# A change to a kernel

A Trainium2 kernel in raw Bass for eight cores. Each change is traced through the code before it is run; then its result is given, and at the end why.

## The inputs

From the reference program:

~~~python
kernel_name = 'mk_hybrid_d2_jaxref_r8_1127d9'
~~~

The reference program's inputs, by name, type and shape, before any split over the cores:

~~~text
L0_attn_a_resid_pre: float32 [8, 256, 256]
L0_attn_a_Wq: float32 [2048, 256]
L0_attn_a_Wk: float32 [2048, 256]
L0_attn_a_Wv: float32 [2048, 256]
L0_attn_a_Wo: float32 [256, 2048]
L0_attn_b_attn_norm_w: float32 [256]
L0_attn_b_Wq: float32 [256, 256]
L0_attn_b_Wk: float32 [256, 256]
L0_attn_b_Wv: float32 [256, 256]
L0_attn_b_Wg: float32 [256, 256]
L0_attn_b_Wo: float32 [256, 256]
L0_attn_b_conv_wq: float32 [256, 4]
L0_attn_b_conv_wk: float32 [256, 4]
L0_attn_b_conv_wv: float32 [256, 4]
L0_attn_b_gnorm_w: float32 [32]
L0_attn_b_mlp_norm_w: float32 [256]
L0_attn_b_W_gate: float32 [256, 704]
L0_attn_b_W_down: float32 [352, 256]
L0_ffn_router_w: float32 [16, 256]
L0_ffn_w_gate: float32 [16, 256, 176]
L0_ffn_w_up: float32 [16, 256, 176]
L0_ffn_w_down: float32 [16, 176, 256]
L0_ffn_sh_gate: float32 [256, 704]
L0_ffn_sh_up: float32 [256, 704]
L0_ffn_sh_down: float32 [704, 256]
L0_ffn_sh_gate_w: float32 [256, 1]
L1_attn_a_Wq: float32 [2048, 256]
L1_attn_a_Wk: float32 [2048, 256]
L1_attn_a_Wv: float32 [2048, 256]
L1_attn_a_Wg: float32 [2048, 256]
L1_attn_a_Wo: float32 [256, 2048]
L1_attn_a_Ws1: float32 [16, 256]
L1_attn_a_Ws2: float32 [1024, 16]
L1_attn_a_bs2: float32 [1024]
L1_attn_a_g_norm_weight: float32 [128]
L1_attn_b_norm_w: float32 [256]
L1_attn_b_select_proj_w: float32 [256, 256]
L1_attn_b_select_proj_b: float32 [256]
L1_attn_b_select_gate: float32 [256]
L1_attn_b_x_proj_w: float32 [384, 256]
L1_attn_b_dt_proj_w: float32 [256, 128]
L1_attn_b_dt_proj_b: float32 [256]
L1_attn_b_A_log: float32 [256, 128]
L1_attn_b_D_param: float32 [256]
L1_attn_b_out_proj_w: float32 [256, 256]
L1_ffn_gate_w: float32 [8, 256]
L1_ffn_w1: float32 [8, 176, 256]
L1_ffn_w2: float32 [8, 256, 176]
L1_ffn_w3: float32 [8, 176, 256]
L1_ffn_sw1: float32 [352, 256]
L1_ffn_sw2: float32 [256, 352]
L1_ffn_sw3: float32 [352, 256]
~~~

## The kernel

This version passes the check below. Parts that the changes do not touch are left out, as marked.

~~~python
from contextlib import ExitStack
import numpy as np
import concourse.bass as bass
from concourse import mybir
F32 = mybir.dt.float32
BF16 = mybir.dt.bfloat16
F32R = mybir.dt.float32r
ALU = mybir.AluOpType
ACT = mybir.ActivationFunctionType
AX = mybir.AxisListType.X
P = 128
CORES = 8
S, D = 256, 256
KC = D // P
CT = S // P
LN_EPS = 1e-5
CAUSAL = S + P
class Chain:
    def __init__(self, eng, sem):
        self.eng, self.sem, self.k = eng, sem, 0
    def mark(self, ins):
        ins.then_inc(self.sem, 1)
        self.k += 1
    def wait(self, carrier=None):
# ... lines 25 to 64 left out
class Shared:
    def __init__(self, nc, ctx, dram):
# ... lines 67 to 70 left out
        self.xT = sb("xT", [P, KC, S])
        self.bn = sb("bn", [P, CT, 6])
# ... lines 73 to 75 left out
        self.ident = sb("ident", [P, P])
        self.identb = sb("identb", [P, P], BF16)
        self.scratch, self.warm = sb("scratch", [P, 1]), sb("warm", [P, 1])
# ... lines 79 to 81 left out
        self.var_ready, self.rstd_ready, self.x_taken, self.normed, self.cleared = (
            ctx.enter_context(nc.semaphore(name)) for name in ("var_ready", "rstd_ready", "x_taken", "normed", "cleared"))
        self.norms = self.takes = self.clears = 0
        self.sems = [[]]
        self.chain = Chain(nc.vector, ctx.enter_context(nc.semaphore("own")))
# ... lines 87 to 101 left out
def dve_layer_norm(nc, sh, dve, chain, x, x_taken):
    if x is not None:
        for j in range(CT):
            chain.mark(nc.vector.bn_stats(sh.bn[:, j, :], x[:, j, :]))
    chain.wait(carrier=sh.scratch[:, :])
    for j in range(CT):
        chain.mark(nc.vector.bn_aggr(sh.moments[:, j, :], sh.bn[:, j, :]))
    chain.wait()
    nc.vector.tensor_scalar(sh.var_eps[:, :], sh.moments[:, :, 1], LN_EPS, None, ALU.add).then_inc(sh.var_ready, 1)
    if x_taken:
        dve.wait_ge(sh.x_taken, sh.takes)
    sh.norms += 1
    if sh.clears:
        dve.wait_ge(sh.cleared, sh.clears)
    dve.wait_ge(sh.rstd_ready, sh.norms)
    for j in range(CT):
        nc.vector.tensor_scalar(sh.xn[:, j, :], sh.x[:, j, :], sh.moments[:, j, 0:1], sh.rstd[:, j:j + 1],
                                ALU.subtract, ALU.mult).then_inc(sh.normed, 1)
def pe_residual(nc, sh, out):
    nc.tensor.matmul(out, sh.ident[:, :], sh.x[:, :, :], start=True, stop=False, skip_group_check=True)
def act_first_table(nc, sh):
    nc.scalar.activation(sh.warm[:, :], sh.minus_half[:, 0:1], ACT.Exp)
def act_finish(nc, sh, act, outs):
    act.wait_ge(sh.var_ready, sh.norms + 1)
    for x, out in outs:
        last = nc.scalar.activation(x, out, ACT.Copy)
    last.then_inc(sh.x_taken, 1)
    sh.takes += 1
# ... lines 130 to 133 left out
    nc.tensor.matmul(bank, highs[0], highs[1], start=start, stop=False, **kw)
    nc.tensor.matmul(bank, highs[0], lows[1], start=False, stop=False, **kw)
    return nc.tensor.matmul(bank, lows[0], highs[1], start=False, stop=stop, **kw)
# ... lines 137 to 139 left out
    for kc in range(KC):
# ... lines 141 to 146 left out
        for kc in range(KC):
# ... lines 148 to 150 left out
def pe_stay_busy(nc, sh, bank, products):
    source = sh.ident[:, :].rearrange("p (a t) -> p a t", a=1).broadcast_to([P, 4, P])
    for _ in range(products):
        nc.tensor.matmul(bank.rearrange(BANK4[len(bank.shape)], t=P), sh.ident[:, :], source, start=True, stop=True,
                         skip_group_check=True)
BANK4 = {2: "p (a t) -> p a t", 3: "p a (b t) -> p (a b) t"}
def load_stage(nc, sh, following):
    x_in, cleared = sh.sem("x_in"), sh.sem("ld_cleared")
    sh.ident_ready = sh.sem("ld_ident")
    block = sh.block
    @block.sync
    def _(sp):
# ... lines 163 to 165 left out
    def _(act):
# ... lines 167 to 169 left out
    def _(pool):
        nc.gpsimd.memset(sh.minus_half[:, :], -0.5).then_inc(cleared, 1)
        nc.gpsimd.memset(sh.ident[:, :], 0.0).then_inc(cleared, 1)
# ... lines 173 to 179 left out
    def _(dve):
# ... lines 181 to 188 left out
def l0_attention_block(nc, sh, loads, following):
# ... lines 190 to 205 left out
    with ExitStack() as ctx:
        sb = lambda name, shape, dt=F32: ctx.enter_context(nc.sbuf_tensor(f"a0_{name}", shape, dt))
        ps = lambda name, shape: ctx.enter_context(nc.psum_tensor(f"a0_{name}", shape, F32))
# ... lines 209 to 224 left out
        def _(sp):
# ... lines 226 to 233 left out
        def _(pe):
# ... lines 235 to 271 left out
            def values(h):
# ... lines 273 to 276 left out
                nc.tensor.matmul(zb[:, 0, :], v[:, h // 2 % 2, 0, h % 2, :], probsT[:, h % 2, 0:S], start=True, stop=False,
                                 skip_group_check=True)
                nc.tensor.matmul(zb[:, 0, P:S], v[:, h // 2 % 2, 1, h % 2, :], probsT[:, h % 2, S:CAUSAL], start=False, stop=True,
                                 skip_group_check=True).then_inc(z_done, 1)
# ... lines 281 to 316 left out
        def _(act):
            def high_qk(h):
# ... lines 319 to 321 left out
                nc.scalar.activation(w_h[:, h % SPLIT, 0:2, :], w[:, h % RING, 0:2, :], ACT.Copy).then_inc(qk_high, 1)
            def high_vo(h):
                if h >= SPLIT:
                    act.wait_ge(wo_done, h - SPLIT + 1)
                nc.scalar.activation(w_h[:, h % SPLIT, 2:4, :], w[:, h % RING, 2:4, :], ACT.Copy).then_inc(vo_high, 1)
            def take_qk(h):
# ... lines 328 to 330 left out
                nc.scalar.activation(q[:, h % 2, :], qkb[h % 2][:, 0, :], ACT.Copy, scale=SCALE).then_inc(q_ready, 1)
                nc.scalar.activation(k[:, h % 2, :], qkb[h % 2][:, 1, :], ACT.Copy).then_inc(k_ready, 1)
            def take_v(pair):
# ... lines 334 to 336 left out
                nc.scalar.activation(v[:, pair % 2, :, :, :], vb[pair % 2][:, :, :].rearrange("p j (a e) -> p j a e", a=2),
                                     ACT.Copy).then_inc(v_ready, 1)
# ... lines 339 to 348 left out
            for kc in range(KC):
                act.wait_ge(xT_banked, kc + 1)
                nc.scalar.activation(x_h[:, kc, :], qkb[kc][:, 0, :], ACT.Copy).then_inc(x_high, 1)
# ... lines 352 to 375 left out
        def _(pool):
# ... lines 377 to 398 left out
        def _(dve):
# ... lines 400 to 467 left out
def ffn_block(nc, sh, loads, following, table_next, tag, weights, experts, top, n_tiles, shared, gated):
# ... lines 469 to 471 left out
    BANKS, RING, SPLITS = 4, FFN_RING, 7
# ... lines 473 to 475 left out
    s = lambda name: sh.sem(f"{tag}_{name}")
# ... lines 477 to 484 left out
    with ExitStack() as ctx:
        sb = lambda name, shape, dt=F32: ctx.enter_context(nc.sbuf_tensor(f"{tag}_{name}", shape, dt))
        ps = lambda name, shape, dt=F32: ctx.enter_context(nc.psum_tensor(f"{tag}_{name}", shape, dt))
# ... lines 488 to 513 left out
        def _(sp):
# ... lines 515 to 526 left out
        def _(pe):
            def gate_up(t):
# ... lines 529 to 532 left out
                for a in range(2):
                    for kc in range(KC):
                        cols = slice((a * KC + kc) * P, (a * KC + kc + 1) * P)
# ... lines 536 to 544 left out
            def project(t):
# ... lines 546 to 549 left out
                for j in range(CT):
                    cols = slice(j * P, (j + 1) * P)
                    last = pe_three(nc, out[j][:, :], (hidden_h[:, t % HIDDEN, cols], w_h[:, t % SPLITS, GU:GU + D]),
                                    (hidden_l[:, t % HIDDEN, cols], w_l[:, t % SPLITS, GU:GU + D]),
                                    t in starts, t in ends, skip_group_check=True)
# ... lines 555 to 590 left out
        def _(act):
            def high(t):
# ... lines 593 to 595 left out
                nc.scalar.activation(w_h[:, t % SPLITS, :], w[:, t % RING, :], ACT.Copy).then_inc(w_high, 1)
# ... lines 597 to 601 left out
            def high_hidden(t):
# ... lines 603 to 605 left out
                nc.scalar.activation(hidden_h[:, t % HIDDEN, :], hidden(t), ACT.Copy).then_inc(hidden_high, 1)
# ... lines 607 to 609 left out
            nc.scalar.activation(sh.xT[:, 0, :], gu[0][:, 0, :], ACT.Copy).then_inc(xT_even, 1)
            nc.scalar.activation(x_h[:, 0, :], gu[0][:, 0, :], ACT.Copy).then_inc(x_high, 1)
            act.wait_ge(xT_odd, 1)
            nc.scalar.activation(x_h[:, 1, :], gu[1][:, 0, :], ACT.Copy).then_inc(x_high, 1)
# ... lines 614 to 616 left out
            nc.scalar.activation(exps[:, :, :], logit[:, :, :], ACT.Exp).then_inc(exps_done, 1)
# ... lines 618 to 638 left out
        def _(pool):
# ... lines 640 to 650 left out
        def _(dve):
# ... lines 652 to 701 left out
            nc.vector.tensor_copy(sh.xT[:, 1, :], gu[1][:, 0, :]).then_inc(xT_odd, 1)
# ... lines 703 to 720 left out
            for t in range(T):
# ... lines 722 to 725 left out
                if gated and t == SHARED - 1:
                    dve.wait_ge(down_done, SHARED)
                    for j in range(CT):
                        nc.vector.scalar_tensor_tensor(out=sh.x[:, j, :], in0=out[j][:, :], scalar=gate[:, j:j + 1],
                                                       in1=sh.x[:, j, :], op0=ALU.mult, op1=ALU.add).then_inc(shared_added, 1)
# ... lines 731 to 759 left out
    loads.cols, loads.cols_in = c(d["rt_cols"], [P, KC, 3 * RT_TAPS + 2])
# ... lines 761 to 769 left out
def retention_block(nc, sh, loads, following):
# ... lines 771 to 784 left out
    with ExitStack() as ctx:
        sb = lambda name, shape, dt=F32: ctx.enter_context(nc.sbuf_tensor(f"rt_{name}", shape, dt))
        ps = lambda name: ctx.enter_context(nc.psum_tensor(f"rt_{name}", [P, 2, 2 * S], F32))
        wqkvg, wo, w_gate, w_down = loads.wqkvg, loads.wo, loads.w_gate, loads.w_down
        swap, rope, decay, cols, gnw = loads.swap, loads.rope, loads.decay, loads.cols, loads.gnw
# ... lines 790 to 809 left out
        both = lambda bank: bank[:, :, 0:S]
        flat = lambda t: t.rearrange("p j e -> p (j e)")
        @block.sync
        def _(sp):
# ... lines 814 to 817 left out
        def _(pe):
# ... lines 819 to 862 left out
            def values(h):
                pe.wait_ge(a_ready, h + 1)
                m, i = divmod(h, HT)
                for kb in range(CT):
                    queries = (slice(0, S), slice(S, CAUSAL))[kb]
                    last = nc.tensor.matmul(E[:, m, kb * P:S], v[:, kb, m, i * P:(i + 1) * P], ad[:, h % 4, queries],
                                            start=i == 0 and kb == 0, stop=i == HT - 1 and kb == CT - 1,
                                            skip_group_check=True)
# ... lines 871 to 885 left out
            pe_stay_busy(nc, sh, E[:, 0, :], 6)
# ... lines 887 to 895 left out
            pe_stay_busy(nc, sh, E[:, 0, :], 3)
# ... lines 897 to 908 left out
            for j in range(CT):
                nc.tensor.matmul(E[:, j, 0:D], sh.ident[:, :], sh.x[:, j, :], start=True, stop=False, skip_group_check=True)
                nc.tensor.matmul(E[:, j, 0:D], sh.ident[:, :], hh[:, j, :], start=False, stop=False, skip_group_check=True)
            for t in range(MT):
                pe.wait_ge(hidden_ready, t + 1)
                for j in range(CT):
                    last = nc.tensor.matmul(E[:, j, 0:D], act_g[:, t, j * P:(j + 1) * P], w_down[:, t, :],
                                            start=False, stop=t == MT - 1, skip_group_check=True)
            last.then_inc(down_done, 1)
            pe_stay_busy(nc, sh, A[:, 0, :], 4)
        @block.scalar
        def _(act):
# ... lines 921 to 934 left out
            for kc in range(KC):
                last = nc.scalar.activation(sh.xT[:, kc, :], A[:, kc, 0:S], ACT.Copy, scale=cols[:, kc, 12:13])
            last.then_inc(xT_ready, 1)
            for a, bank in enumerate((Bk, C, E)):
                act.wait_ge(proj_done, a + 1)
                nc.scalar.activation(raw[:, a, :, TAPS - 1:TAPS - 1 + S], both(bank), ACT.Copy).then_inc(raw_ready, 1)
# ... lines 941 to 950 left out
            for m in range(KC):
                act.wait_ge(oT_done, m + 1)
                nc.scalar.activation(oT[:, m, :], E[:, m, 0:S], ACT.Copy).then_inc(oT_ready, 1)
# ... lines 954 to 956 left out
            nc.scalar.activation(featT[:, :, :], both(Bk), ACT.Copy).then_inc(turned_ready, 1)
# ... lines 958 to 960 left out
            for kc in range(KC):
                last = nc.scalar.activation(featT[:, kc, :], Bk[:, kc, 0:S], ACT.Copy, scale=cols[:, kc, 13:14])
# ... lines 963 to 967 left out
            act_finish(nc, sh, act, [(sh.x[:, :, :], both(E))])
        @block.gpsimd
        def _(pool):
# ... lines 971 to 976 left out
            for m in range(KC):
                for i in range(TAPS):
                    last = nc.gpsimd.tensor_scalar(taps[:, m, i, :], sh.ident[:, :], cols[:, m, 2 * TAPS + i:2 * TAPS + i + 1],
# ... lines 980 to 992 left out
        def _(dve):
            chain = sh.chain
            def mean_square(width, count):
                nc.vector.tensor_scalar(ms[:, 0:width], ms[:, 0:width] if width > CT else squares[:, :], 1.0 / count, EPS,
                                        ALU.mult, ALU.add).then_inc(ms_ready, 1)
# ... lines 998 to 1007 left out
            for a in range(2):
                dve.wait_ge(raw_ready, a + 1)
                for i in range(TAPS):
                    for m in range(KC):
                        tap = cols[:, m, a * TAPS + i:a * TAPS + i + 1]
# ... lines 1013 to 1015 left out
                        else:
                            ins = nc.vector.scalar_tensor_tensor(out=conv[:, a, m, :], in0=shifted, scalar=tap,
                                                                 in1=conv[:, a, m, :], op0=ALU.mult, op1=ALU.add)
                        if i < TAPS - 1:
                            chain.mark(ins)
# ... lines 1021 to 1023 left out
            for a, bank in enumerate((Bk, C)):
                dve.wait_ge(swap_done, a + 1)
                chain.link(nc.vector.tensor_tensor(sines[:, :, :], both(bank),
                                                   rope[:, 1, :].rearrange("p (a t) -> p a t", a=1).broadcast_to([P, KC, S]),
                                                   ALU.mult))
                dve.wait_ge(cosed, a + 1)
                nc.vector.tensor_tensor(flat(turned[:, a, :, :]), flat(turned[:, a, :, :]), flat(sines[:, :, :]),
                                        ALU.add).then_inc(rot_ready, 1)
# ... lines 1032 to 1038 left out
            chain.mark(nc.vector.tensor_tensor(gate[:, :, :], gate[:, :, :],
                                               gnw[:, :].rearrange("p (a e) -> p a e", a=1).broadcast_to([P, CT, D]), ALU.mult))
            dve.wait_ge(sq_done, 2)
            chain.link(nc.vector.tensor_reduce(ms[:, :], flat(square[:, :, :]).rearrange("p (g e) -> p g e", e=DK),
                                               AX, ALU.add))
# ... lines 1044 to 1046 left out
            nc.vector.tensor_tensor(
                flat(og[:, :, :]).rearrange("p (g e) -> p g e", e=DK), flat(og[:, :, :]).rearrange("p (g e) -> p g e", e=DK),
                rr[:, :].rearrange("p (g a) -> p g a", a=1).broadcast_to([P, CT * H, DK]), ALU.mult).then_inc(og_ready, 1)
            dve.wait_ge(wo_done, 1)
            nc.vector.tensor_tensor(hh[:, :, :], sh.xn[:, :, :], both(C), ALU.add).then_inc(h_ready, 1)
# ... lines 1052 to 1060 left out
            dve_layer_norm(nc, sh, dve, chain, both(E), True)
# ... lines 1062 to 1071 left out
def l1_attention_block(nc, sh, loads, following):
# ... lines 1073 to 1078 left out
    WV, WO, W_END = 2 * D, 4 * D, 5 * D
# ... lines 1080 to 1099 left out
    with ExitStack() as ctx:
        sb = lambda name, shape, dt=F32: ctx.enter_context(nc.sbuf_tensor(f"a1_{name}", shape, dt))
        ps = lambda name: ctx.enter_context(nc.psum_tensor(f"a1_{name}_bank", [P, 2 * S], F32))
# ... lines 1103 to 1138 left out
        def _(sp):
# ... lines 1140 to 1146 left out
        def _(pe):
            def project_qk(h):
# ... lines 1149 to 1151 left out
                for a_ in range(2):
                    for kc in range(KC):
                        cols = slice(a_ * D + kc * P, a_ * D + (kc + 1) * P)
                        last = pe_three(nc, pair[:, a_, :], (w_h[:, h % SPLIT, cols], x_h[:, kc, :]),
                                        (w_l[:, h % SPLIT, cols], x_l[:, kc, :]), kc == 0, kc == KC - 1)
                last.then_inc(qk_done, 1)
            def project_vg(h, j):
# ... lines 1159 to 1163 left out
                for kc in range(KC):
                    last = pe_three(nc, vg[:, j, :, :], (x_h[:, kc, tokens], both(w_h, kc)),
                                    (x_l[:, kc, tokens], both(w_l, kc)), kc == 0, kc == KC - 1,
                                    skip_group_check=True)
                if j == CT - 1:
                    last.then_inc(vg_done, 1)
            def slots(group, t):
                if group:
                    pe.wait_ge(ok_read, t + 1)
                for j in range(CT):
                    last = nc.tensor.matmul(slotb[:, j, :], low[:, j * P:(j + 1) * P],
                                            ws2[:, group * GROUP * M:(group + 1) * GROUP * M],
                                            start=True, stop=True, skip_group_check=True)
                last.then_inc(slot_done, 1)
            def slot_sums(h):
# ... lines 1179 to 1183 left out
                nc.tensor.matmul(sumb, masks[:, 1, 0:P], es(h), start=True, stop=False, skip_group_check=True)
                nc.tensor.matmul(sumb[:, 1, :], ones[:, :], es(h)[:, 0, :], start=False, stop=True,
                                 skip_group_check=True).then_inc(sum_done, 1)
            def turn_es(h):
                for j in range(CT):
                    last = nc.tensor.transpose(esTb[:, j * P:(j + 1) * P], es(h)[:, j, :], sh.ident[:, :])
                last.then_inc(esT_done, 1)
            def causal_products(bank, keys, queries):
                for kb in range(CT):
                    last = nc.tensor.matmul(bank[:, kb * S:kb * S + S - kb * P], keys[:, kb * P:(kb + 1) * P],
                                            queries[:, kb * P:S], start=True, stop=True, skip_group_check=True)
# ... lines 1195 to 1203 left out
            def ok_products(h):
# ... lines 1205 to 1207 left out
                for half in range(CT):
                    for kb in range(half + 1):
                        last = nc.tensor.matmul(okb[:, half, :], key_block(a, half, kb), es(h)[:, kb, :],
                                                start=kb == 0, stop=kb == half, skip_group_check=True)
                last.then_inc(ok_done, 1)
            def turn_w(h):
# ... lines 1214 to 1216 left out
                for j in range(CT):
                    last = nc.tensor.transpose(wTb[:, j * P:(j + 1) * P], slot_w[:, j, :], sh.ident[:, :])
# ... lines 1219 to 1222 left out
            def o_products(h):
# ... lines 1224 to 1227 left out
                for half in range(CT):
                    for kb in range(half + 1):
                        last = nc.tensor.matmul(o_bank[:, half * DH:(half + 1) * DH], key_block(w2, half, kb),
                                                v[:, h % 2, kb, :], start=kb == 0, stop=kb == half, skip_group_check=True)
                last.then_inc(o_done, 1)
            def turn_o(h):
# ... lines 1234 to 1236 left out
                for j in range(CT):
                    last = nc.tensor.transpose(oTb[:, j * P:(j + 1) * P], og[:, j, :], sh.ident[:, :])
                last.then_inc(oT_done, 1)
            def output(h):
                pe.wait_ge(oT_ready, h + 1)
                pe.wait_ge(wo_low, h + 1)
                for j in range(CT):
                    tokens = slice(j * P, (j + 1) * P)
                    last = pe_three(nc, out[:, j, :], (oT_h[:, tokens], wo_h[:, h % SPLIT, :]),
                                    (oT_l[:, tokens], wo_l[:, h % SPLIT, :]),
                                    False, h == H - 1, skip_group_check=True)
                last.then_inc(wo_done, 1)
            pe_normed_features(nc, sh, pe, (qk_bank, vg_bank), xT_banked)
            pe_residual(nc, sh, out)
# ... lines 1251 to 1254 left out
            for kc in range(KC):
                last = nc.tensor.matmul(o_bank[0:R, 0:S], ws1[:, kc, :], sh.xT[:, kc, :], start=kc == 0, stop=kc == KC - 1)
# ... lines 1257 to 1267 left out
            for t in range(H + 2):
# ... lines 1269 to 1272 left out
                if t == H + 1:
                    pe_stay_busy(nc, sh, vg_bank[:, :], 1)
                if 1 <= t <= H:
                    w2_products(t - 1)
                if t == H:
                    pe_stay_busy(nc, sh, vg_bank[:, :], 1)
# ... lines 1279 to 1291 left out
                if t in (H - 1, H):
                    pe.wait_ge(g_ready, H)
                    pe_stay_busy(nc, sh, vg_bank[:, :], 1)
# ... lines 1295 to 1299 left out
            pe_stay_busy(nc, sh, qk_bank[:, :], 3)
        @block.scalar
        def _(act):
            HALF = DH // 2
            def swap_qk(h):
# ... lines 1305 to 1307 left out
                nc.scalar.activation(swapped[0:HALF, h % 2, :, :], pair[HALF:DH, :, :], ACT.Copy)
                nc.scalar.activation(swapped[HALF:DH, h % 2, :, :], pair[0:HALF, :, :], ACT.Copy).then_inc(qk_swapped, 1)
            def take_v(h):
                act.wait_ge(vg_done, h + 1)
                nc.scalar.activation(v[:, h % 2, :, :], vg[:, :, 0, :], ACT.Copy).then_inc(v_ready, 1)
# ... lines 1313 to 1316 left out
            def exp_slots(group):
# ... lines 1318 to 1320 left out
                nc.scalar.activation(slot_es[:, group % 2, :, :], slot_in[:, :, :], ACT.Exp).then_inc(es_ready, 1)
            def take_esT(h):
                act.wait_ge(esT_done, h + 1)
                nc.scalar.activation(esT[:, h % 2, :], esTb, ACT.Copy).then_inc(esT_ready, 1)
            def high(h, part):
                cols = slice(part * WV, (part + 1) * WV)
# ... lines 1327 to 1329 left out
                nc.scalar.activation(w_h[:, h % SPLIT, cols], w[:, h % RING, cols], ACT.Copy).then_inc(w_high, 1)
            def softmax(h):
                act.wait_ge(shifted, h + 1)
                nc.scalar.activation(exps[:, :, :], ok[:, :, :], ACT.Exp).then_inc(exps_done, 1)
            def take_wT(h):
                act.wait_ge(wT_done, h + 1)
                nc.scalar.activation(wT[:, :], wTb, ACT.Copy).then_inc(wT_ready, 1)
# ... lines 1337 to 1344 left out
            def take_oT(h):
# ... lines 1346 to 1348 left out
                nc.scalar.activation(oT_h[:, :], oTb, ACT.Copy, scale=gn_half[:, 0:1]).then_inc(oT_high, 1)
            def high_wo(h):
                if h >= SPLIT:
                    act.wait_ge(wo_done, h - SPLIT + 1)
                nc.scalar.activation(wo_h[:, h % SPLIT, :], w[:, h % RING, WO:W_END], ACT.Copy).then_inc(wo_high, 1)
            act.wait_ge(sh.var_ready, sh.norms)
            high(0, 0)
            for kc, bank in enumerate((qk_bank, vg_bank)):
                act.wait_ge(xT_banked, kc + 1)
                nc.scalar.activation(x_h[:, kc, :], bank[:, 0:S], ACT.Copy).then_inc(x_high, 1)
            for kc, bank in enumerate((qk_bank, vg_bank)):
                act.wait_ge(x_low, kc + 1)
                nc.scalar.activation(sh.xT[:, kc, :], bank[:, 0:S], ACT.Copy).then_inc(xT_ready, 1)
# ... lines 1362 to 1365 left out
            nc.scalar.activation(low[0:R, :], o_bank[0:R, 0:S], ACT.Copy).then_inc(low_ready, 1)
# ... lines 1367 to 1399 left out
            act_finish(nc, sh, act, [(sh.x[:, :, :], out)])
        @block.gpsimd
        def _(pool):
# ... lines 1403 to 1406 left out
            def rotate(h):
                pool.wait_ge(qk_swapped, h + 1)
                nc.gpsimd.tensor_tensor(swapped[:, h % 2, :, :], swapped[:, h % 2, :, :],
                                        rope[:, 1, :].rearrange("p (a t) -> p a t", a=1).broadcast_to([P, 2, S]),
# ... lines 1411 to 1414 left out
            def low_w(h, part):
                cols = slice(part * WV, (part + 1) * WV)
                pool.wait_ge(w_high, 2 * h + part + 1)
                pool_low(nc, w[:, h % RING, cols], w_h[:, h % SPLIT, cols], w_l[:, h % SPLIT, cols]).then_inc(w_low, 1)
# ... lines 1419 to 1442 left out
        def _(dve):
            chain = sh.chain
            def wide(v_, n_):
                return v_.rearrange("p (j a) -> p j a", a=1).broadcast_to([P, CT, n_])
            def cos_qk(h):
# ... lines 1448 to 1450 left out
                nc.vector.tensor_tensor(cosed[:, h % 2, :, :], pair,
                                        rope[:, 0, :].rearrange("p (a t) -> p a t", a=1).broadcast_to([P, 2, S]),
                                        ALU.mult).then_inc(qk_cosed, 1)
            def sum_qk(h):
                dve.wait_ge(qk_cosed, h + 1)
                dve.wait_ge(qk_sined, h + 1)
                nc.vector.tensor_tensor(qk[:, h % 2, :, :], cosed[:, h % 2, :, :], swapped[:, h % 2, :, :], ALU.add).then_inc(qk_ready, 1)
            def take_g(h):
# ... lines 1459 to 1461 left out
                nc.vector.scalar_tensor_tensor(out=gate[:, h % 2, :, :], in0=tanh[:, :, :],
                                               scalar=1.0, in1=vg[:, :, 1, :], op0=ALU.add, op1=ALU.mult).then_inc(g_ready, 1)
# ... lines 1464 to 1482 left out
            def slot_weights(h):
                dve.wait_ge(exps_done, h + 1)
                chain.link(nc.vector.tensor_reduce(total[:, :], exps[:, :, :], AX, ALU.add))
                chain.mark(nc.vector.reciprocal(inv[:, :], total[:, :]))
                chain.link(nc.vector.tensor_tensor(exps[:, :, :], exps[:, :, :], enz[:, :, :], ALU.mult))
                nc.vector.tensor_tensor(slot_w[:, :, :], exps[:, :, :], wide(inv[:, :], M), ALU.mult).then_inc(w_ready, 1)
            def mean_square(h):
                dve.wait_ge(squares_done, h + 1)
                nc.vector.tensor_scalar(ms[:, :], squares[:, :], 1.0 / DH, EPS, ALU.mult, ALU.add).then_inc(ms_ready, 1)
# ... lines 1492 to 1539 left out
            dve_layer_norm(nc, sh, dve, chain, out, True)
SS_STATES, SS_GROUPS, SS_ROWS = 128, 4, 32
SS_PARTS = 3
def ssm_loads(sh):
    d, loads = sh.dram, Loads(sh.block_inputs)
    c = loads.constant
    loads.cols, loads.cols_in = c(d["ss_cols"], [P, KC, 5])
# ... lines 1547 to 1552 left out
    loads.w_out, loads.w_out_in = c(d["ss_w_out"], [P, KC, D])
    return loads
def ssm_block(nc, sh, loads, following):
    NS, G, RN, PARTS = SS_STATES, SS_GROUPS, SS_ROWS, SS_PARTS
    ROWS = PARTS * RN
    PAIRS = NS // 2
    DEEP, SLOTS, BANKS, CROWS = 4, 2, 2, 6
    LAG = 3
    by_turning = lambda k: k >= 4 and k % 3 != 0
    direct = [k for k in range(PAIRS) if not by_turning(k)]
    products = lambda k: sum(j <= k for j in direct)
    turns = lambda k: k + 1 - products(k)
    EPS, FAR, LEAST = 1e-6, 1e25, 1e-22
    s = lambda name: sh.sem(f"ss_{name}")
    a_exp, a_ready, bias_ready = s("a_exp"), s("a_ready"), s("bias_ready")
    sq_done, ms_ready, r_ready, normed = s("sq_done"), s("ms_ready"), s("r_ready"), s("normed")
    turned, xT_ready, hsT_ready = s("turned"), s("xT_ready"), s("hsT_ready")
    select_done, mask_ready, xg_ready = s("select_done"), s("mask_ready"), s("xg_ready")
    proj_done, delta_ready, dt_done = s("proj_done"), s("delta_ready"), s("dt_done")
# ... lines 1572 to 1578 stand in the diff
    b_spread, decay_ready = s("b_spread"), s("decay_ready")
    bT_done, bT_ready, uT_done, uT_ready = s("bT_done"), s("bT_ready"), s("uT_done"), s("uT_ready")
    scaled, dbu_turned = s("scaled"), s("dbu_turned")
    dbu_ready, state_ready, hc_ready, last_hc, added = (
        s("dbu_ready"), s("state_ready"), s("hc_ready"), s("last_hc"), s("added"))
    y_ready, proj_out = s("y_ready"), s("proj_out")
    with ExitStack() as ctx:
        sb = lambda name, shape, dt=F32: ctx.enter_context(nc.sbuf_tensor(f"ss_{name}", shape, dt))
        ps = lambda name: ctx.enter_context(nc.psum_tensor(f"ss_{name}", [P, 2, S], F32))
        w_sel, w_delta, w_bc, w_dt, w_out = loads.w_sel, loads.w_delta, loads.w_bc, loads.w_dt, loads.w_out
        onehot, cols, a_log = loads.onehot, loads.cols, loads.a_log
        a_neg = sb("a_neg", [P, KC, NS])
        gated_bias, warm = sb("gated_bias", [P, KC]), sb("warm", [P, KC])
# ... lines 1592 to 1594 left out
        hsT, mask, xg, yT = (sb(n, [P, KC, S]) for n in ("hsT", "mask", "xg", "yT"))
# ... lines 1596 to 1601 left out
        uT, bT = sb("uT", [P, CT, D]), sb("bT", [P, CT, NS])
        scaled_u = sb("scaled_u", [P, 2, 2, CT, D])
        decay, state, hc = (sb(n, [P, DEEP, 2, KC, S]) for n in ("decay", "state", "hc"))
        crow = sb("crow", [P, CROWS, 2, S])
        dbu = [ctx.enter_context(nc.psum_tensor(f"ss_dbu{i}", [P, 2, KC, S], F32)) for i in range(SLOTS)]
        b_rows, spare, y = [ps(f"b_rows{i}") for i in range(BANKS)], ps("spare"), ps("y")
        flat = lambda t: t.rearrange("p k t -> p (k t)")
        selected, step, x_turned, hs_turned = dbu[1][:, 1, :, :], dbu[0][:, 1, :, :], dbu[0], dbu[1][:, 0, :, :]
        u_turned, b_turned = dbu[1][:, 0, :, :], dbu[1][:, 1, 0, :].rearrange("p (h n) -> p h n", h=CT)
        UNITS = [(b_rows[0], 0, 0), (b_rows[1], 1, 0), (y, 0, 2), (spare, 1, 2)]
        block = sh.block
        @block.sync
        def _(sp):
# ... lines 1615 to 1617 left out
            for c in range(2):
                sp.wait_ge(c_taken, c + 1)
                sp.dma_start(c_rows[2 * RN * c:2 * RN * (c + 1), :].rearrange("(g r) t -> r g t", r=RN),
                             c_source[:, 2 * c:2 * c + 2, :]).then_inc(c_stored[c], 16)
            for k in range(PAIRS):
                sp.wait_ge(c_stored[2 * k // (2 * RN)], 16)
                if k >= CROWS:
                    sp.wait_ge(hc_ready, k - CROWS + 1)
                sp.dma_start(crow[:, k % CROWS, :, :],
                             c_rows[2 * k:2 * k + 2, :].rearrange("(a i) t -> a i t", a=1).broadcast_to([P, 2, S])
                             ).then_inc(crow_in[k % CROWS], 16)
        @block.tensor
        def _(pe):
            sh.wait_normed(pe)
            pe_stay_busy(nc, sh, spare[:, :, :], 2)
            pe.wait_ge(normed, 1)
            pe_features(nc, normal, sh.ident, (x_turned[:, 0, 0, :], x_turned[:, 1, 0, :]), turned)
            pe_features(nc, sh.xn, sh.ident, (hs_turned[:, 0, :], hs_turned[:, 1, :]), turned)
            pe.wait_ge(xT_ready, 1)
            pe.wait_ge(*loads.w_sel_in)
            for m in range(KC):
                for kc in range(KC):
                    last = nc.tensor.matmul(selected[:, m, :], w_sel[:, kc, m * P:(m + 1) * P], sh.xT[:, kc, :],
                                            start=kc == 0, stop=kc == KC - 1, skip_group_check=True)
            last.then_inc(select_done, 1)
            pe_stay_busy(nc, sh, spare[:, :, :], 2)
            def project_rows(unit):
                bank, bc, g0 = UNITS[unit]
                for g in range(2):
                    for kc in range(KC):
                        last = nc.tensor.matmul(bank[0:ROWS, g, :], w_bc[:, kc, bc * G + g0 + g, :], xg[:, kc, :],
                                                start=kc == 0, stop=kc == KC - 1, skip_group_check=True)
# ... lines 1650 to 1657 left out
            for m in range(KC):
                last = nc.tensor.matmul(step[:, m, :], w_dt[:, m * P:(m + 1) * P], delta[:, :], start=True, stop=True,
                                        skip_group_check=True)
# ... lines 1661 to 1664 left out
            project_rows(2)
            project_rows(3)
            pe.wait_ge(mask_ready, 1)
            for half in range(CT):
                for kc in range(KC):
                    last = nc.tensor.matmul(b_turned[:, half, :].rearrange("p (g r) -> p g r", g=G),
                                            xg[:, kc, half * P:(half + 1) * P], w_bc[:, kc, 0:G, 0:RN],
# ... lines 1672 to 1681 stand in the diff
                for half in range(CT):
                    for kc in range(KC):
                        last = nc.tensor.transpose(u_turned[:, half, kc * P:(kc + 1) * P], u[:, kc, half * P:(half + 1) * P],
                                                   sh.ident[:, :])
                last.then_inc(uT_done, 1)
            def turn(k):
                pe.wait_ge(scaled, turns(k))
                pe.wait_ge(state_ready, k - SLOTS + 1)
                if turns(k) == 1:
                    pe.wait_ge(bT_ready, 1)
                    pe.wait_ge(uT_ready, 1)
                for i in range(2):
                    for kc in range(KC):
                        for half in range(CT):
                            last = nc.tensor.transpose(dbu[k % SLOTS][:, i, kc, half * P:(half + 1) * P],
                                                       scaled_u[:, turns(k) % 2, i, half, kc * P:(kc + 1) * P], sh.ident[:, :])
                last.then_inc(dbu_turned, 1)
            def spread_b(n):
                k = direct[n]
                pe.wait_ge(packed_ready, 1 if 2 * k < 2 * RN else 2)
                if n >= BANKS:
                    pe.wait_ge(dbu_ready, n - BANKS + 1)
                for i in range(2):
                    g, r = divmod(2 * k + i, RN)
                    last = nc.tensor.matmul(b_rows[n % BANKS][:, i, :], onehot[:, r, :], packed[:, g, :],
# ... lines 1707 to 1718 stand in the diff
                                                skip_group_check=True)
                last.then_inc(added, 1)
            spread_b(0)
            turn_u()
            for k in range(PAIRS):
                if k + 1 in direct:
                    spread_b(direct.index(k + 1))
                if by_turning(k):
# ... lines 1727 to 1744 stand in the diff
            for j in range(CT):
                last = nc.scalar.activation(square[:, j, :], sh.xn[:, j, :], ACT.Square, accum_out=squares[:, j:j + 1])
            last.then_inc(sq_done, 1)
            act.wait_ge(*loads.a_log_in)
            nc.scalar.activation(flat(a_neg[:, :, :]), flat(a_log[:, :, :]), ACT.Exp).then_inc(a_exp, 1)
            act.wait_ge(bias_ready, 1)
            act.wait_ge(turned, KC)
            for kc in range(KC):
                last = nc.scalar.activation(sh.xT[:, kc, :], x_turned[:, kc, 0, :], ACT.Copy, scale=cols[:, kc, 0:1])
            last.then_inc(xT_ready, 1)
            act.wait_ge(select_done, 1)
            for m in range(KC):
                last = nc.scalar.activation(mask[:, m, :], selected[:, m, :], ACT.Sigmoid, scale=cols[:, m, 2:3],
                                            bias=gated_bias[:, m:m + 1])
            last.then_inc(mask_ready, 1)
            act.wait_ge(proj_done, 1)
            nc.scalar.activation(delta[:, :], y[:, 0, :], ACT.Copy).then_inc(delta_ready, 1)
            nc.scalar.activation(warm[:, :], gated_bias[:, :], ACT.Exp)
            def high(b):
                bank, _, g0 = UNITS[2 * b]
                act.wait_ge(bc_done, 2 * b + 1)
                nc.scalar.activation(packed[:, g0:g0 + 2, :], bank[0:ROWS, :, :], ACT.Copy).then_inc(high_ready, 1)
            def mid(b):
                g0 = UNITS[2 * b][2]
                act.wait_ge(rest_ready, b + 1)
                for part in range(1, PARTS):
                    mine = (slice(RN * part, RN * (part + 1)), slice(g0, g0 + 2))
                    last = nc.scalar.activation(packed[mine], rest[mine], ACT.Copy)
                last.then_inc(mid_ready, 1)
            def take_c(c):
                bank, _, g0 = UNITS[2 * c + 1]
                act.wait_ge(bc_done, 2 * c + 2)
                nc.scalar.activation(c_source[:, g0:g0 + 2, :], bank[0:RN, :, :], ACT.Copy).then_inc(c_taken, 1)
            act.wait_ge(dt_in, KC)
            nc.scalar.activation(flat(mask[:, :, :]), flat(z[:, :, :]), ACT.Tanh, scale=0.5).then_inc(dt_tanh, 1)
            act.wait_ge(dt_neg, 1)
            nc.scalar.activation(flat(e[:, :, :]), flat(e[:, :, :]), ACT.Exp).then_inc(dt_exp, 1)
# ... lines 1782 to 1792 stand in the diff
                if k >= DEEP:
                    act.wait_ge(state_ready, k - DEEP + 1)
                for i in range(2):
                    for m in range(KC):
                        last = nc.scalar.activation(decay[:, k % DEEP, i, m, :], dt[:, m, :], ACT.Exp,
                                                    scale=a_neg[:, m, 2 * k + i:2 * k + i + 1])
                last.then_inc(decay_ready, 1)
            def take_u():
                act.wait_ge(uT_done, 1)
                nc.scalar.activation(uT[:, :, :], u_turned, ACT.Copy).then_inc(uT_ready, 1)
            def scale(k):
                if turns(k) == 1:
                    act.wait_ge(uT_ready, 1)
                    act.wait_ge(bT_ready, 1)
                if turns(k) > 2:
                    act.wait_ge(dbu_turned, turns(k) - 2)
                for i in range(2):
                    for half in range(CT):
                        last = nc.scalar.activation(scaled_u[:, turns(k) % 2, i, half, :], uT[:, half, :], ACT.Copy,
# ... lines 1812 to 1822 stand in the diff
                    high(1)
# ... lines 1824 to 1836 stand in the diff
                    pool.wait_ge(added, k - DEEP + 1)
                nc.gpsimd.tensor_tensor(hc[:, i, 0:n, :, :], state[:, i, 0:n, :, :],
                                        crow[:, k % CROWS, 0:n, :].rearrange("p (i a) t -> p i a t", a=1).broadcast_to([P, n, KC, S]),
                                        ALU.mult).then_inc(hc_ready, 1)
            pool_rstd(nc, sh, pool)
        @block.vector
        def _(dve):
            chain = sh.chain
            link = chain.link
            dve.wait_ge(sq_done, 1)
            nc.vector.tensor_scalar(ms[:, :], squares[:, :], 1.0 / D, EPS, ALU.mult, ALU.add).then_inc(ms_ready, 1)
            dve.wait_ge(*loads.cols_in)
            nc.vector.tensor_tensor(gated_bias[:, :], cols[:, :, 1], cols[:, :, 2], ALU.mult).then_inc(bias_ready, 1)
# ... lines 1850 to 1856 left out
            nc.vector.tensor_copy(hsT[:, :, :], hs_turned).then_inc(hsT_ready, 1)
            dve.wait_ge(mask_ready, 1)
            dve.wait_ge(xT_ready, 1)
            nc.vector.tensor_tensor(flat(xg[:, :, :]), flat(mask[:, :, :]), flat(sh.xT[:, :, :]), ALU.mult).then_inc(xg_ready, 1)
            def rest_rows(b):
                bank, _, g0 = UNITS[2 * b]
                dve.wait_ge(high_ready, b + 1)
                nc.vector.tensor_tensor(rest[:, g0:g0 + 2, :], bank[0:ROWS, :, :], packed[:, g0:g0 + 2, :],
                                        ALU.subtract).then_inc(rest_ready, 1)
# ... lines 1866 to 1872 left out
            for m in range(KC):
                nc.vector.tensor_scalar(z[:, m, :], step[:, m, :], cols[:, m, 3:4], None, ALU.add).then_inc(dt_in, 1)
            dve.wait_ge(dt_in, KC)
            nc.vector.scalar_tensor_tensor(out=flat(e[:, :, :]), in0=flat(z[:, :, :]), scalar=-1.0, in1=flat(z[:, :, :]),
                                           op0=ALU.mult, op1=ALU.min).then_inc(dt_neg, 1)
            dve.wait_ge(dt_tanh, 1)
            chain.mark(nc.vector.scalar_tensor_tensor(out=flat(mask[:, :, :]), in0=flat(mask[:, :, :]), scalar=-1.0,
                                                      in1=flat(mask[:, :, :]), op0=ALU.mult, op1=ALU.min))
# ... lines 1881 to 1891 stand in the diff
            chain.wait()
            link(nc.vector.scalar_tensor_tensor(out=flat(dt[:, :, :]), in0=flat(z[:, :, :]), scalar=0.0,
                                                in1=flat(low[:, :, :]), op0=ALU.max, op1=ALU.add))
            nc.vector.tensor_tensor(flat(u[:, :, :]), flat(dt[:, :, :]), flat(xg[:, :, :]), ALU.mult).then_inc(u_ready, 1)
            dve.wait_ge(u_ready, 1)
# ... lines 1897 to 1903 stand in the diff
                if k >= SLOTS:
                    dve.wait_ge(state_ready, k - SLOTS + 1)
                dve.wait_ge(b_spread, products(k))
                nc.vector.tensor_tensor(
                    dbu[k % SLOTS][:, :, :, :],
                    u[:, :, :].rearrange("p (a k) t -> p a k t", a=1).broadcast_to([P, 2, KC, S]),
                    b_rows[(products(k) - 1) % BANKS][:, :, :].rearrange("p (i a) t -> p i a t", a=1).broadcast_to([P, 2, KC, S]),
                    ALU.mult).then_inc(dbu_ready, 1)
            def scan(k):
                i = k % DEEP
                dve.wait_ge(decay_ready, k + 1)
                if by_turning(k):
                    dve.wait_ge(dbu_turned, turns(k))
                else:
                    dve.wait_ge(dbu_ready, products(k))
                if k >= DEEP:
                    dve.wait_ge(hc_ready, k - DEEP + 1)
                nc.vector.tensor_tensor_scan(state[:, i, :, :, :].rearrange("p i k t -> p (i k t)"),
                                             decay[:, i, :, :, :].rearrange("p i k t -> p (i k t)"),
                                             dbu[k % SLOTS][:, :, :, :].rearrange("p i k t -> p (i k t)"),
                                             0.0, ALU.mult, ALU.add).then_inc(state_ready, 1)
# ... lines 1925 to 1933 stand in the diff
                    rest_rows(1)
                if k == 4:
                    last_rows(1)
            i = (PAIRS - 1) % DEEP
# ... lines 1938 to 1952 stand in the diff
    return np.where(key[None, :] > query, np.float32(-1e33), key[None, :].astype(np.float32)).astype(np.float32)
def head_rows(w, heads):
    return w.reshape(heads, P, KC, P).transpose(0, 3, 2, 1).reshape(heads, P, KC * P)
def head_out(w, heads):
    return w.reshape(D, heads, P).transpose(1, 2, 0)
def pack_rest(i):
    out = {}
# ... lines 1960 to 1989 left out
    out["ss_w_bc"] = np.broadcast_to(groups, (P, KC, 2 * SS_GROUPS, SS_PARTS, SS_ROWS)).reshape(
# ... lines 1991 to 1994 left out
    out["ss_onehot"] = np.broadcast_to(hot[:, :, None], (96, 32, P)).astype(mybir.dt.np(BF16))
    out["a1_gn"] = g["g_norm_weight"].reshape(P, 1)
    return out
def rope_table(width):
# ... lines 1999 to 2002 left out
    one = np.stack([np.concatenate([cos, cos]), np.concatenate([-sin, sin])], 1)
    return np.tile(one, (P // width, 1, 1)).astype(np.float32)
# ... lines 2005 to 2045 left out
def program(nc, d):
    with ExitStack() as ctx:
        sh = Shared(nc, ctx, d)
# ... lines 2049 to 2068 left out
        def _(sp):
# ... lines 2070 to 2083 left out
~~~

## The check

Each version is built for the chip and then run in the instruction-level simulator with its race detector on. The run must end, and the outputs must be finite and agree with the reference within bounds. A version can fail by a data race, a semaphore race, a deadlock, NaN or inf, wrong values, a read of memory that it has not written, or a refusal by the build. The simulator fills memory that was never written with NaN and refuses most reads of bytes that still belong to an earlier tile.

## Change 1, to the kernel above

~~~diff
--- before.py
+++ after.py
@@ -1572,7 +1572,7 @@
     dt_in, dt_neg, dt_tanh, dt_exp, dt_sum, dt_ln = (
         s("dt_in"), s("dt_neg"), s("dt_tanh"), s("dt_exp"), s("dt_sum"), s("dt_ln"))
     dt_ready, u_ready = s("dt_ready"), s("u_ready")
-    warmed, c_taken = s("warmed"), s("c_taken")
+    c_taken = s("c_taken")
     c_stored, crow_in = [s(f"c_stored{i}") for i in range(2)], [s(f"crow{i}_in") for i in range(CROWS)]
     bc_done, high_ready, rest_ready, mid_ready, packed_ready = (
         s("bc_done"), s("high_ready"), s("rest_ready"), s("mid_ready"), s("packed_ready"))
@@ -1672,10 +1672,6 @@
                                             start=kc == 0, stop=kc == KC - 1, skip_group_check=True)
             last.then_inc(bT_done, 1)
             pe.wait_ge(hsT_ready, 1)
-            for _ in range(2):
-                last = nc.tensor.matmul(dbu[1][:, 0, :, :], sh.ident[:, :], sh.xT[:, :, :], start=True, stop=True,
-                                        skip_group_check=True)
-            last.then_inc(warmed, 1)
             pe.wait_ge(*loads.onehot_in)
             pe.wait_ge(u_ready, 1)
             def turn_u():
@@ -1707,12 +1703,12 @@
                                             start=True, stop=True, skip_group_check=True)
                 last.then_inc(b_spread, 1)
             def add(k):
-                pe.wait_ge(hc_ready, k + 1)
-                if k == PAIRS - 1:
-                    pe.wait_ge(last_hc, 1)
+                pe.wait_ge(hc_ready, min(k + 1, PAIRS - 1))
                 if k == 0:
                     pe.wait_ge(rest_ready, 2)
                 for i in range(2):
+                    if k == PAIRS - 1:
+                        pe.wait_ge(last_hc, i + 1)
                     for m in range(KC):
                         last = nc.tensor.matmul(y[:, m, :], sh.ident[:, :], hc[:, k % DEEP, i, m, :],
                                                 start=k == 0 and i == 0 and m == 0, stop=k == PAIRS - 1 and i == 1,
@@ -1727,18 +1723,21 @@
                     turn(k)
                 if k >= LAG:
                     add(k - LAG)
-            for k in range(PAIRS - LAG, PAIRS):
+            for k in range(PAIRS - LAG, PAIRS - 1):
                 add(k)
             pe.wait_ge(dbu_ready, len(direct))
-            pe_residual(nc, sh, b_rows[0][:, :, :])
-            pe.wait_ge(y_ready, 1)
+            for j in range(CT):
+                nc.tensor.matmul(b_rows[j][:, 0, :], sh.ident[:, :], sh.x[:, j, :], start=True, stop=False, skip_group_check=True)
+            add(PAIRS - 1)
             pe.wait_ge(*loads.w_out_in)
-            for j in range(CT):
-                for kc in range(KC):
-                    last = nc.tensor.matmul(b_rows[0][:, j, :], yT[:, kc, j * P:(j + 1) * P], w_out[:, kc, :],
+            for kc in range(KC):
+                pe.wait_ge(y_ready, kc + 1)
+                for j in range(CT):
+                    last = nc.tensor.matmul(b_rows[j][:, 0, :], yT[:, kc, j * P:(j + 1) * P], w_out[:, kc, :],
                                             start=False, stop=kc == KC - 1, skip_group_check=True)
-            last.then_inc(proj_out, 1)
-            pe_stay_busy(nc, sh, spare[:, :, :], 4)
+                    if kc == KC - 1:
+                        last.then_inc(proj_out, 1)
+            pe_stay_busy(nc, sh, spare[:, :, :], 3)
         @block.scalar
         def _(act):
             sh.wait_normed(act)
@@ -1782,11 +1781,9 @@
             high(0)
             act.wait_ge(dt_sum, 1)
             nc.scalar.activation(flat(low[:, :, :]), flat(w1[:, :, :]), ACT.Ln).then_inc(dt_ln, 1)
+            nc.scalar.activation(warm[:, :], gated_bias[:, :], ACT.Exp)
+            mid(0)
             take_c(0)
-            mid(0)
-            take_c(1)
-            act.wait_ge(bT_done, 1)
-            nc.scalar.activation(bT[:, :, :], b_turned, ACT.Copy).then_inc(bT_ready, 1)
             act.wait_ge(dt_ready, 1)
             act.wait_ge(a_ready, 1)
             def decays(k):
@@ -1812,11 +1809,15 @@
                                                     scale=bT[:, half, 2 * k + i:2 * k + i + 1])
                 last.then_inc(scaled, 1)
             decays(0)
+            act.wait_ge(bT_done, 1)
+            nc.scalar.activation(bT[:, :, :], b_turned, ACT.Copy).then_inc(bT_ready, 1)
             for k in range(PAIRS):
+                if k == 0:
+                    take_u()
                 if k + 1 < PAIRS:
                     decays(k + 1)
                 if k == 0:
-                    take_u()
+                    take_c(1)
                 if by_turning(k + 2) and k + 2 < PAIRS:
                     scale(k + 2)
                 if k == 0:
@@ -1824,13 +1825,15 @@
                 if k == 2:
                     mid(1)
             act_first_table(nc, sh)
-            act_finish(nc, sh, act, [(sh.x[:, :, :], b_rows[0][:, :, :])])
+            act_finish(nc, sh, act, [(sh.x[:, j, :], b_rows[j][:, 0, :]) for j in range(CT)])
         @block.gpsimd
         def _(pool):
             pool.wait_ge(ms_ready, 1)
             nc.gpsimd.tensor_tensor(rr[:, :], ms[:, :], sh.minus_half[:, 0:CT], ALU.pow).then_inc(r_ready, 1)
             for k in range(PAIRS):
-                i, n = k % DEEP, 2 if k < PAIRS - 1 else 1
+                i, n = k % DEEP, 2 if k < PAIRS - 1 else 0
+                if not n:
+                    continue
                 pool.wait_ge(state_ready, k + 1)
                 pool.wait_ge(crow_in[k % CROWS], 16 * (k // CROWS + 1))
                 if k >= DEEP:
@@ -1881,11 +1884,11 @@
             dve.wait_ge(dt_exp, 1)
             nc.vector.tensor_scalar(flat(w1[:, :, :]), flat(e[:, :, :]), 1.0, None, ALU.add).then_inc(dt_sum, 1)
             dve.wait_ge(dt_sum, 1)
+            rest_rows(0)
             link(nc.vector.scalar_tensor_tensor(out=flat(e[:, :, :]), in0=flat(w1[:, :, :]), scalar=-1.0,
                                                 in1=flat(e[:, :, :]), op0=ALU.add, op1=ALU.subtract))
             link(nc.vector.scalar_tensor_tensor(out=flat(e[:, :, :]), in0=flat(mask[:, :, :]), scalar=-1.0,
                                                 in1=flat(e[:, :, :]), op0=ALU.add, op1=ALU.mult))
-            rest_rows(0)
             dve.wait_ge(dt_ln, 1)
             chain.mark(nc.vector.scalar_tensor_tensor(out=flat(low[:, :, :]), in0=flat(e[:, :, :]), scalar=0.5,
                                                       in1=flat(low[:, :, :]), op0=ALU.mult, op1=ALU.add))
@@ -1897,7 +1900,7 @@
             nc.vector.memset(dt[:, :, 0:1], FAR).then_inc(dt_ready, 1)
             def product(k):
                 if k == 0:
-                    dve.wait_ge(warmed, 1)
+                    dve.wait_ge(dt_in, KC)
                 if k == 1:
                     dve.wait_ge(bT_ready, 1)
                     dve.wait_ge(uT_ready, 1)
@@ -1925,9 +1928,11 @@
             last_rows(0)
             product(0)
             for k in range(PAIRS):
-                if k + 1 in direct and not by_turning(k):
+                if k and k + 1 in direct and not by_turning(k):
                     product(k + 1)
                 scan(k)
+                if k == 0:
+                    product(1)
                 if k + 2 in direct and by_turning(k + 1):
                     product(k + 2)
                 if k == 1:
@@ -1938,15 +1943,18 @@
             dve.wait_ge(state_ready, PAIRS)
             dve.wait_ge(crow_in[(PAIRS - 1) % CROWS], 16 * ((PAIRS - 1) // CROWS + 1))
             dve.wait_ge(added, PAIRS - DEEP)
-            nc.vector.tensor_tensor(hc[:, i, 1, :, :], state[:, i, 1, :, :],
-                                    crow[:, (PAIRS - 1) % CROWS, 1:2, :].broadcast_to([P, KC, S]), ALU.mult).then_inc(last_hc, 1)
+            for one in range(2):
+                nc.vector.tensor_tensor(hc[:, i, one, :, :], state[:, i, one, :, :],
+                                        crow[:, (PAIRS - 1) % CROWS, one:one + 1, :].broadcast_to([P, KC, S]),
+                                        ALU.mult).then_inc(last_hc, 1)
             dve.wait_ge(added, PAIRS)
             for m in range(KC):
-                last = nc.vector.scalar_tensor_tensor(out=yT[:, m, :], in0=hsT[:, m, :], scalar=cols[:, m, 4:5],
-                                                      in1=y[:, m, :], op0=ALU.mult, op1=ALU.add)
-            last.then_inc(y_ready, 1)
-            dve.wait_ge(proj_out, 1)
-            dve_layer_norm(nc, sh, dve, chain, b_rows[0][:, :, :], True)
+                nc.vector.scalar_tensor_tensor(out=yT[:, m, :], in0=hsT[:, m, :], scalar=cols[:, m, 4:5],
+                                               in1=y[:, m, :], op0=ALU.mult, op1=ALU.add).then_inc(y_ready, 1)
+            for j in range(CT):
+                dve.wait_ge(proj_out, j + 1)
+                chain.mark(nc.vector.bn_stats(sh.bn[:, j, :], b_rows[j][:, 0, :]))
+            dve_layer_norm(nc, sh, dve, chain, None, True)
 def alibi_keys():
     key = np.concatenate([np.arange(P), np.arange(S)])
     query = np.arange(P)[:, None] + np.concatenate([np.zeros(P), np.full(S, P)])[None, :]
~~~

### Trace

1. The hunks, in order.
 - Semaphore `warmed` is dropped; `c_taken` stays.
 - PE: two matmuls into `dbu[1][:, 0]` and their `warmed` increment go.
 - PE `add`: `hc_ready` is capped at 63; `last_hc` is now awaited per half.
 - PE tail: the residual and output go to `b_rows[j][:, 0, :]`; `add(63)` moves after the residual; `y_ready` and `proj_out` count to 2; the filler matmuls drop from 4 to 3.
 - ACT: an extra `warm` Exp; `mid(0)` now precedes `take_c(0)`; the `bT` copy follows `decays(0)`; `take_u()` leads trip 0; `take_c(1)` moves into trip 0.
 - ACT finish: two copies, one for each `b_rows[j]`.
 - Pool: trip 63 is skipped.
 - DVE: `rest_rows(0)` is earlier; `product(0)` waits on `dt_in`; `product(1)` comes after `scan(0)`; DVE writes both last `hc` halves; `y_ready` is per m; `bn_stats` is inline.

2. Removed `warmed`. `product(0)` writes `dbu[0]`, two banks. Bank 0 held `x_turned`, read by ACT before `xT_ready`, which DVE awaits for `xg`. Bank 1 held `step`, read by DVE itself into `z`, and `dve.wait_ge(dt_in, KC)` covers those reads. PE's turns and step matmuls come before those reads. On `dbu[1]`, `turn_u` writes the bank of `hs_turned`, and PE still has `pe.wait_ge(hsT_ready, 1)`. Closed.

3. `add` and Pool. Pool increments `hc_ready` for k = 0..62, so 63 in total; `min(64, 63)` is reachable. `scan(63)` asks for 60 and SP asks for 63 - 6 + 1 = 58. For k = 63, DVE writes both halves of `hc` slot 3 after `added >= 60`, meaning `add(59)`, the last reader of that slot, is done. `add(63)` awaits `last_hc` 1 and then 2. The counts meet.

4. PE tail. `add(62)`, then `dbu_ready >= len(direct)`: every product has read `b_rows`, so the residual may overwrite both banks. Each `b_rows[j]` is [P, 2, 256] fp32, 2 KiB, one bank. The residual uses `start=True` on each bank and the later matmuls use False, so the group is opened properly. `add(63)` raises `added` to 64; DVE then makes `yT[:, 0]` and `yT[:, 1]`, each with `y_ready`, and PE awaits `kc + 1`. At kc = 1 each j increments `proj_out`; DVE reads bank j after `j + 1`. PE writes bank 1 while DVE reads bank 0: different banks. `dve_layer_norm` with `x=None` begins with `chain.wait`, covering the marked `bn_stats`. ACT reads the banks only after `var_ready`. These hold.

5. DVE front. `rest_rows(0)` waits `high_ready >= 1`; ACT runs `high(0)` before `act.wait_ge(dt_sum, 1)`, so there is no cycle. The links on `e` keep their own waits. `mid(0)` needs `rest_ready >= 1`, already issued.

6. Does the new ACT order deadlock? ACT: Ln, warm, `mid(0)`, `take_c(0)`, wait `dt_ready`, `decays(0)`, `bT`, `take_u`, `decays(1)`, `take_c(1)`, `high(1)`. `take_u` needs `uT_done`, which PE gives after `spread_b(0)`, which needs `packed_ready >= 1` and so `mid(0)`. `scan(0)` needs `decay_ready` 1 and `dbu_ready` 1. `product(1)` awaits `bT_ready` and `uT_ready`, given without help from it. Every wait is fed.

7. What did the order `take_c(0)`, `mid(0)` protect? `UNITS[1]` is `(b_rows[1], 1, 0)`, so `take_c(0)` is ACT reading `b_rows[1]`: `nc.scalar.activation(c_source[:, g0:g0 + 2, :], bank[0:RN, :, :], ACT.Copy).then_inc(c_taken, 1)`. The next writer of that bank is `spread_b(1)` on PE: `nc.tensor.matmul(b_rows[n % BANKS][:, i, :], ...)` with n = 1.

8. PE waits before `spread_b(1)`: `packed_ready >= 1` (k = 1, 2 < 64). `if n >= BANKS` is false, since n = 1 and BANKS = 2, so no `dbu_ready` wait applies. Earlier on PE come `hsT_ready`, `onehot_in` and `u_ready`, then `spread_b(0)` and `turn_u()`, whose body holds no wait.

9. Formerly `packed_ready` followed the mid step on ACT, which sat behind `take_c(0)`; ScalarE's queue is strict FIFO by the Trainium skill's PSUM page, so the chain covered the read. Now `mid(0)` comes first; `mid_ready` fires at its end, before `take_c(0)` has read anything. The body of `last_rows` is left out; by the names it turns `mid_ready` into `packed_ready`.

10. Could another printed wait restore the order? `u_ready` depends on ACT's Ln (`dt_ln`), which precedes both copies. `c_taken` is awaited only by SP in the printed lines, leading to `crow_in`, Pool and `hc_ready`; PE first awaits `hc_ready` at k = 3. `bT_ready` and `uT_ready` are ACT signals after `take_c(0)`, but PE awaits them only in `turn(4)`; `product(1)` awaits them on DVE, after `spread_b(1)` may already have run. `packed_ready` comes from DVE's `last_rows(0)`, ahead of `product(0)`. So no printed edge runs from ACT's read to PE's write.

11. Can the overlap occur? After `mid(0)`, ACT starts `take_c(0)` over 2 x 256 elements while DVE does `last_rows(0)`; PE then does `spread_b(0)`, eight transposes and `spread_b(1)`. Usually the copy would finish first, but only by timing. The Trainium skill's PSUM page says a TensorE write and a ScalarE read on one bank and quadrant collide in hardware, so a semaphore is required.

12. Does the same hazard touch `take_c(1)`? It reads `spare`, next written by the final `pe_stay_busy`. `turn(4)` awaits `scaled`, which ACT issues after `take_c(1)`; ordered. Bank `y`: `add(0)` awaits `rest_ready >= 2`, which follows `high(1)` and `rest_rows(1)`; ordered.

13. Weighing: counts, banks, accumulation flags and deadlock close. One fault remains: the PE write to `b_rows[1]` in `spread_b(1)` is unordered with ACT's `take_c(0)` read since `mid(0)` was moved ahead. Values would probably stay right by timing, but the race detector is expected to report the pair. Residual doubt lies in unprinted waits in `last_rows` and on PE. The forecast is a data race on that PSUM bank.

Verdict before the run: it fails with a data race (chance of passing: 17 in 100).

### Result

The version failed with a data race.

~~~text
PsumBankConflict: PSUM bank conflict (core 0): PE WRITE(ss_b_rows1) and the earlier Activation READ(ss_b_rows1) both use PSUM bank 5, partitions 0-31, and nothing orders them: the earlier instruction is Activation instruction #596 and engine PE is only synchronized with Activation instructions through #595.
Prior Instruction I-8876 : ACT Activation wait:S[ss_bc_done]>=2 out=[dt.float32@ss_c_source_set:[[1024, 32], [1, 512]]] in=[dt.float32@ss_b_rows1_set:[[512, 32], [1, 512]], 0, 1, 0] func=ActivationFunctionType.Copy  update:S[ss_c_taken]++1
Current Instruction I-8018 :  PE Matmult wait:S[ss_packed_ready]>=1 out=[dt.float32@ss_b_rows1_set:[[512, 128], [1, 256]]] in=[dt.bfloat16@ss_packed_set:[[1024, 96], [1, 256]], dt.bfloat16@attn_inputs_set+5908:[[21504, 96], [1, 128]]] start_tensor_calc=True stop_tensor_calc=True tile_size=(128, 128) tile_position=(0, 0) 
~~~

## Trying a fix

Steps 7 to 10 found it: Activation #596, waiting on `ss_bc_done` >= 2, is `take_c(0)`; #595 ends `mid(0)`; the Matmult is `spread_b(1)` on `ss_b_rows1`, bank 5. PE needs `c_taken` >= 1 there. That keeps `mid(0)` first and `spread_b(0)` free.

~~~diff
--- before.py
+++ after.py
@@ -1696,4 +1696,6 @@
                 k = direct[n]
                 pe.wait_ge(packed_ready, 1 if 2 * k < 2 * RN else 2)
+                if n == 1:
+                    pe.wait_ge(c_taken, 1)
                 if n >= BANKS:
                     pe.wait_ge(dbu_ready, n - BANKS + 1)
~~~

The wait makes PE follow the completed read of `b_rows[1]`. `take_c(0)` needs only `bc_done` >= 2, raised by PE before any spread, so no cycle forms. The second `c_taken` increment follows the first on ACT, so the count is safe. Later writes of that bank follow on PE. `take_c(1)` and the bank of `y` stay ordered. The remaining risk is a second fault behind this one, in the split tail or in left-out lines; it looks small. Chance of passing: 88 in 100.

The patched version passed the check.

The run confirms the added wait on `c_taken`: every check passes, though not on a chip. It cures the fault and gives up only the overlap of `spread_b(1)` with the read. The try's "`take_c(0)` needs only `bc_done` >= 2" is false: ACT first passes `dt_sum` >= 1 and `rest_ready` >= 1, neither needing a spread. That PE raises `bc_done` before then rests on left-out lines. The other hunks were not tested alone.

## Why change 1 failed

The message shows that PE's waits reach ACT only through #595, the end of `mid(0)`. Before the change `take_c(0)` stood ahead of `mid(0)` on ACT's FIFO queue, so a wait that reached the end of `mid(0)` also covered the read. Moved behind `mid(0)`, the read is covered by no wait on PE. The body of `last_rows`, through which `mid_ready` would become `packed_ready`, is left out.

The deciding rule is the message's, and the Trainium skill's PSUM page agrees: a TensorE write and a ScalarE read on one bank and quadrant at once raise a collision error, and the read mostly returns wrong data. A run on the chip would go wrong if the two overlap; whether timing brings that about was not tested.

The trace in hindsight. The forecast was right, with the right cause; steps 7 to 10 decided it.

Two details of the trace are false, and neither moves the verdict. Step 2 puts `x_turned` in bank 0 alone: `x_turned[:, 1, 0, :]` lies in bank 1 of `dbu[0]`, which `step` used later; the wait on `xT_ready` covers ACT's reads in both banks. Step 11 counts eight transposes between `spread_b(0)` and `spread_b(1)`: `turn_u()` issues CT x KC = 4.

Step 9 rested on the left-out body of `last_rows`, and step 10 on printed waits alone. The message settles what both steps needed: PE is synchronized with ACT through #595 and no further, so no left-out wait covers the read. The patched version's pass with one more wait agrees.

To carry over. When compute reads on one in-order queue are reordered around a step that signals another engine, list which later writers of the memory that was read relied on that signal to cover the read, and check that each is still ordered after the read, by a wait on the read itself, on a later compute instruction or drain of that engine, or on something issued behind such a wait.
